# A change to a kernel

A Trainium2 kernel in raw Bass. Each change is traced through the code before it is run; then its result is given, and at the end why.

## The inputs

From the reference program:

~~~python
kernel_name = 'mk_adaln_attn_ffn_d1_seqx_r4_2ea6de'
~~~

The reference program's inputs, by name, type and shape:

~~~text
x: float32 [8, 256, 1024]
itok_B_0_23: int32 [8]
itok_B_3_7: int32 [8]
L0_cond_W: float32 [1024, 1024]
L0_cond_b: float32 [1024]
L0_cond_lora_As: float32 [32, 1024, 16]
L0_cond_lora_Bs: float32 [32, 16, 1024]
L0_attn_w_q: float32 [1024, 1024]
L0_attn_w_k: float32 [1024, 256]
L0_attn_w_v: float32 [1024, 256]
L0_attn_w_o: float32 [1024, 1024]
L0_cond2_weight: float32 [8, 1024, 1024]
L0_ffn_router_w: float32 [4, 1024]
L0_ffn_A: float32 [4, 16, 1024]
L0_ffn_B: float32 [4, 1024, 16]
~~~

## The kernel

This version passes the check below. Parts that the changes do not touch are left out, as marked.

~~~python
from contextlib import ExitStack
import numpy as np
import concourse.bass as bass
from concourse import mybir
P = 128
B, T, D = 8, 256, 1024
KT = D // P
H, G, HD = 32, 8, 32
HG = H // G
NKV = G * HD
NQKV = D + 2 * NKV
R = 16
LORA_SCALE = 2.0
E = 4
ER = E * R
EC = ER + E
FFN_SCALE = 4.0
T2 = 2 * T
PAIRS = B // 2
# ... lines 20 to 25 left out
AX = mybir.AxisListType
# ... lines 27 to 33 left out
def f(ap):
    return ap.bitcast(F32)
BASE = 16512
WQ = BASE
SMALL = WQ + NB * 2 * D * 4
R0 = SMALL + 1024
R1 = R0 + 32768
R2 = R1 + 22528
# ... lines 42 to 44 left out
    def at(name, shape, dt, offset):
        return nc.alloc_sbuf_tensor_at(name, shape, dt, offset=offset)
    return at
def fold_stage(nc, sem, at, ctx, wq, id_sb, idx_sb, ones, W, Wqkv, bias, lora_BT, ident, idx, idx2_sb, idx2,
               b_scratch, bb_scratch):
    st = Stage()
    w_hi, w_lo = at("w_hi", [P, KT, D], F32R, R0), at("w_lo", [P, KT, D], F32R, R1)
    w_raw = at("w_raw", [P, KT, D], F32, R1)
    q_hi, q_lo = at("q_hi", [P, KT, 512], F32R, R1 + 32768), at("q_lo", [P, KT, 512], F32R, R1 + 49152)
# ... lines 54 to 60 left out
    psF = ctx.enter_context(nc.psum_tensor("psF", [P, 8, 512], F32))
# ... lines 62 to 65 left out
    w_hi_done, w_lo_done = sem("w_hi_done"), sem("w_lo_done")
    q_hi_done, q_lo_done = sem("q_hi_done"), sem("q_lo_done")
# ... lines 68 to 78 left out
    def bank(j, m):
        return (m + 2 * j) % 8
# ... lines 81 to 142 left out
    def vector(dve, ahead):
# ... lines 144 to 146 left out
        def accumulate(j):
# ... lines 148 to 151 left out
            for k in range(KT):
                dve.wait_ge(q_lo_done, KT * j + k + 1)
                for part, q in enumerate((q_hi, q_lo)):
                    n = 2 * (KT * j + k) + part
                    if k == 0 and part == 0:
                        dve.tensor_scalar(acc[:], f(q[:, k]), bias_sb[:, k:k + 1], None, ALU.mult).then_inc(acc_done, 1)
                    else:
                        dve.wait_ge(acc_done, n)
                        dve.scalar_tensor_tensor(acc[:], f(q[:, k]), bias_sb[:, k:k + 1], acc[:],
                                                 ALU.mult, ALU.add).then_inc(acc_done, 1)
        for k in range(KT):
            split_q(0, k)
            dve.wait_ge(w_hi_done, k + 1)
            dve.tensor_tensor(w_lo[:, k], w_raw[:, k], f(w_hi[:, k]), ALU.subtract).then_inc(w_lo_done, 1)
        dve.wait_ge(bt_hi_done, 1)
        dve.tensor_tensor(by_batch(bt_lo[:]), bt_raw[:], by_batch(f(bt_hi[:])), ALU.subtract).then_inc(bt_lo_done, 1)
        dve.wait_ge(id_landed, 16)
        for j in range(CHUNKS):
# ... lines 170 to 172 left out
            for m in range(KT):
                dve.wait_ge(tile_hi, KT * j + m + 1)
                units, cols = slice(CB * j, CB * (j + 1)), slice(m * P, (m + 1) * P)
                dve.tensor_tensor(wq[:, units, 1, cols], psF[:, bank(j, m)].rearrange("p (u c) -> p u c", u=CB),
                                  f(wq[:, units, 0, cols]), ALU.subtract).then_inc(tile_lo, 1)
# ... lines 178 to 180 left out
            else:
                ahead(dve, True)
            dve.wait_ge(bp_hi_done, j + 1)
            dve.tensor_tensor(bp[:, 1], psF[:, bank(j, 0)], f(bp[:, 0]), ALU.subtract).then_inc(bp_done, 1)
            dve.wait_ge(brow_hi_done, j + 1)
# ... lines 186 to 193 stand in the diff
                for m in range(KT):
                    if j and k == 0:
                        if m < 6:
                            pe.wait_ge(tile_lo, KT * (j - 1) + m + 3)
                        elif m == 6:
# ... lines 199 to 201 left out
                    for i, (w, q) in enumerate(((w_hi, q_hi), (w_hi, q_lo), (w_lo, q_hi))):
                        mm = pe.matmul(psF[:, bank(j, m)], w[:, k, m * P:(m + 1) * P], q[:, k],
                                       start=(k == 0 and i == 0), stop=(k == KT - 1 and i == 2))
                    if k == KT - 1:
                        mm.then_inc(tile_done, 1)
                if j == CHUNKS - 1 and k < KT - 1:
                    mm.then_inc(w_used, 1)
# ... lines 209 to 211 left out
            for k in range(KT):
                for i, (b, q) in enumerate(((bt_hi, q_hi), (bt_hi, q_lo), (bt_lo, q_hi))):
                    mm = pe.matmul(psF[:, bank(j, 0)], b[:, k].rearrange("p b r -> p (b r)"), q[:, k],
                                   start=(k == 0 and i == 0), stop=(k == KT - 1 and i == 2))
                mm.then_inc(b_used, 1)
# ... lines 217 to 220 left out
            pe.matmul(psF[0:2, bank(j, 1)], ones[:, 0:2], acc[:], start=True, stop=True).then_inc(bias_done, 1)
    st.sync, st.gpsimd, st.scalar, st.vector, st.tensor = sync, gpsimd, scalar, vector, tensor
    return st
WORK = [
    ([], ["q2:0-4"]),
    (["v0"], ["q2:4-8"]),
# ... lines 227 to 231 left out
    (["q5:0-4"], ["q5:4-5"]),
    (["q5:5-8"], ["q6:0-2"]),
    (["q6:2-4"], ["q6:4-6"]),
    (["q6:6-8"], ["q7:0-3"]),
    (["q7:3-6"], ["q7:6-8"]),
    ([], ["+u"]),
    (["+k0:0-4"], ["+k0:4-8"]),
# ... lines 239 to 244 stand in the diff
ND = len(SEQ_DVE)
# ... lines 246 to 252 stand in the diff
        if p < PAIRS:
            yield p, u, first, end
def finished(n, part):
    return [(p, u) for p, u, _, end in work(n, part) if end == KT]
def evacuated(n, part):
    units = [(p, u) for p, u in finished(n, part) if u != "q7"]
    if part == 0 and n:
        units += [(p, u) for p, u in finished(n - 1, 1) if u == "q7"]
    return units
def unit(p, u):
    return NS * p + SEQ.index(u)
def dve_unit(p, u):
    return ND * p + SEQ_DVE.index(u)
def attend_stage(nc, sem, at, ctx, wq, id_sb, idx_sb, ones, nmax, nmax_parts, before, ahead, xT, lora_A, b_scratch,
                 bb_scratch, oT):
    KK = 2
    TILES = 4
    QS = 3
    st = Stage()
    x = at("x_hl", [P, KT, 2, T2], F32R, R0)
    x_raw = at("x_raw", [P, KT, 2, T2], F32, R0)
    p_sum = at("p_sum", [P, HG * T], F32, R1)
    a_stack = at("a_stack", [P, 2, KT, 4 * R], F32R, R1 + 8192)
    u_t = at("u_t", [32, T2], F32, R1 + 12288)
    a_raw = at("a_raw", [P, 2, KT, R], F32, R1 + 12288)
    u_stack = at("u_stack", [98, T2], F32R, R1 + 14336)
    b_stack = at("b_stack", [98, NQKV], F32R, R1 + 16384)
    k_stack = at("k_stack", [98, 2, G, T], F32R, R2)
    q_stack = at("q_stack", [98, QS, 2, HG, T], F32R, R2 + 16384)
    probs = at("probs", [P, KK, HG * T], F32, R2 + 40960)
    v_sb = at("v_sb", [P, 2, KK, G, HD], F32, R2 + 49152)
    nmax_rows = at("nmax_rows", [16, 2, P], F32, R2 + 53248)
    o_sb = at("o_sb", [P, 2, T], F32, R2 + 54272)
    rden = at("rden", [P, T], F32, R2 + 56320)
    psP = ctx.enter_context(nc.psum_tensor("psP", [P, 2, 512], F32))
    psS = ctx.enter_context(nc.psum_tensor("psS", [P, 2, 512], F32))
    psT = ctx.enter_context(nc.psum_tensor("psT", [P, 2, 512], F32))
    psO = ctx.enter_context(nc.psum_tensor("psO", [P, 2, T], F32))
    psM = ctx.enter_context(nc.psum_tensor("psM", [P, 512], F32))
# ... lines 292 to 296 left out
    proj_done, proj_act, proj_dve = sem("proj_done"), sem("proj_act"), sem("proj_dve")
# ... lines 298 to 300 left out
    s_done, s_max = sem("s_done"), sem("s_max")
    nmax_hi, nmax_lo = sem("nmax_hi"), sem("nmax_lo")
    turned, rows_done = sem("turned"), sem("rows_done")
    rows_landed = [sem(f"rows_landed{i}") for i in range(2)]
    st_done, exp_done = sem("st_done"), sem("exp_done")
    sum_done, pv_done, rden_done, o_copied = sem("sum_done"), sem("pv_done"), sem("rden_done"), sem("o_copied")
    o_stored = [sem(f"o_stored{i}") for i in range(2)]
    st.proj_done, st.proj_act, st.proj_dve, st.s_max = proj_done, proj_act, proj_dve, s_max
    st.exp_done, st.pv_done, st.o_copied, st.o_stored = exp_done, pv_done, o_copied, o_stored
# ... lines 310 to 314 left out
    def bank(p, u):
        return unit(p, u) % 2
# ... lines 317 to 330 left out
    def split_a_hi(act, p):
# ... lines 332 to 334 left out
        for c in range(2):
            ins = nc.scalar.activation(a_stack[:, c, :, c * R:(c + 1) * R], a_raw[:, c], ACT.Copy)
        ins.then_inc(a_hi_done, 1)
    def split_a_lo(dve, p):
        dve.wait_ge(a_hi_done, p + 1)
        for c in range(2):
            ins = dve.tensor_tensor(a_stack[:, c, :, (2 + c) * R:(3 + c) * R], a_raw[:, c],
# ... lines 342 to 356 left out
    def sync(sp):
        def load_b(p):
            if p:
                sp.wait_ge(proj_done, unit(p, "u"))
            for part, row in ((0, 0), (1, 32), (0, 64)):
                sp.dma_start(f(b_stack[row:row + 32]), b_scratch[part, 32 * p:32 * p + 32]).then_inc(b_landed, 16)
            sp.dma_start(f(b_stack[96:98]), bb_scratch).then_inc(b_landed, 16)
        def double(p, u):
            j = int(u[1:] or 0)
            if u[0] in "qk":
                sp.wait_ge(proj_act, unit(p, u) + 1)
# ... lines 368 to 370 left out
            elif u[0] == "k":
                sp.dma_start(f(k_stack[32:64, :, 4 * j:4 * j + 4]),
                             f(k_stack[0:32, :, 4 * j:4 * j + 4])).then_inc(k_dup[j], 16)
        def step(n):
            p, s = n // STEPS, n % STEPS
            more = n < N and p + 1 < PAIRS
            if 1 <= n <= N:
                _, _, c, slot = where(n - 1)
                sp.wait_ge(rows_done, n)
                for part in range(2):
                    sp.dma_start(f(q_stack[96 + part:97 + part, slot, c].rearrange("p h t -> p (h t)")),
                                 nmax_rows[8 * part:8 * part + 8, (n - 1) % 2]).then_inc(rows_landed[(n - 1) % 2], 16)
            for unit_ in evacuated(n, 0):
                double(*unit_)
            if n >= 3:
                po, go, co, _ = where(n - 3)
                sp.wait_ge(o_copied, n - 2)
                sp.dma_start(oT[2 * po + co, :, go], o_sb[:, (n - 3) % 2]).then_inc(o_stored[(n - 3) % 2], 16)
            if more:
                for k in {10: range(0, 3), 11: range(3, KT)}.get(s, ()):
                    load_x(sp, p + 1, k)
            for unit_ in evacuated(n, 1):
                double(*unit_)
            if more and s == 12:
                load_b(p + 1)
            ahead.sync(sp, n)
# ... lines 397 to 403 stand in the diff
    def gpsimd(pool):
        def load_a(p):
            for c in range(2):
                slot = pool.value_load(idx_sb[0:1, 2 * p + c:2 * p + c + 1], min_val=0, max_val=31)
                pool.dma_start(a_raw[:, c], lora_A[bass.ds(slot, 1)].rearrange("s p k r -> p (s k) r")
                               ).then_inc(a_landed, 16)
        pool.wait_ge(before.w_used, 6)
# ... lines 411 to 415 left out
        pool.wait_ge(before.bias_done, CHUNKS)
        pool.memset(f(k_stack[96:98]), 1.0).then_inc(filled, 1)
        for n in range(N):
            p, s = n // STEPS, n % STEPS
# ... lines 420 to 429 stand in the diff
            act.wait_ge(proj_done, unit(p, "u") + 1)
            nc.scalar.activation(u_t[:], psP[32:64, bank(p, "u")], ACT.Copy).then_inc(proj_act, 1)
            act.wait_ge(proj_dve, dve_unit(p, "u") + 1)
            nc.scalar.activation(u_stack[0:32], u_t[:], ACT.Copy, scale=LORA_SCALE).then_inc(u_hi_done, 1)
            act.wait_ge(u_hi_done, p + 1)
            nc.scalar.activation(u_stack[32:64], f(u_stack[0:32]), ACT.Copy).then_inc(u_dup_done, 1)
        def copy_heads(p, u, to):
            act.wait_ge(proj_done, unit(p, u) + 1)
            for h in range(HG):
                ins = nc.scalar.activation(to(h), both(psP[32 * h:32 * h + 32, bank(p, u)]), ACT.Copy)
                if h == 1:
                    ins.then_inc(half_hi, 1)
            ins.then_inc(proj_act, 1)
        def copy_k(p, j):
            if p:
                act.wait_ge(st_done, TILES * (STEPS * (p - 1) + 8 * (j + 1)))
            copy_heads(p, f"k{j}", lambda i: k_stack[0:32, :, 4 * j + i])
        def copy_q(p, g):
            slot, read_by = (G * p + g) % QS, 2 * (G * p + g - QS) + 1
            if read_by >= 0:
                act.wait_ge(st_done, TILES * (read_by + 1))
            copy_heads(p, f"q{g}", lambda h: q_stack[0:32, slot, :, h])
        def copy_v(p, t):
            c = t // 2
            act.wait_ge(proj_done, unit(p, f"v{t}") + 1)
            if p:
                act.wait_ge(pv_done, STEPS * p + c - 1)
            nc.scalar.activation(v_sb[:, c, t % 2], psP[:, bank(p, f"v{t}"), 0:NKV].rearrange("p (g d) -> p g d", g=G),
                                 ACT.Copy).then_inc(proj_act, 1)
# ... lines 459 to 463 left out
        def exp(n, i):
            act.wait_ge(st_done, TILES * n + i + 1)
            if i == 0 and n:
                act.wait_ge(pv_done, n)
            nc.scalar.activation(probs[:, i % 2, (i // 2) * 512:(i // 2 + 1) * 512], psT[:, i % 2],
                                 ACT.Exp, scale=ATT_SCALE).then_inc(exp_done, 1)
        def step(n):
            p, s = n // STEPS, n % STEPS
            more = n < N and p + 1 < PAIRS
            if 1 <= n <= N:
                act.wait_ge(turned, n)
                nc.scalar.activation(nmax_rows[:, (n - 1) % 2], psM[0:16, 0:P], ACT.Copy).then_inc(rows_done, 1)
            if more and s == 12:
                for k in (6, 7):
                    split_x_hi(act, p + 1, k)
            if 2 <= n <= N + 1:
                exp(n - 2, 0)
                exp(n - 2, 1)
            if more and s == 11:
                for k in range(3):
                    split_x_hi(act, p + 1, k)
            for unit_ in evacuated(n, 0):
                evacuate(*unit_)
            for unit_ in evacuated(n, 1):
                if unit_[1][0] == "v":
                    evacuate(*unit_)
            if 2 <= n <= N + 1:
                exp(n - 2, 2)
                exp(n - 2, 3)
            if more and s == 8:
                split_a_hi(act, p + 1)
            if more and s == 11:
                for k in range(3, 6):
                    split_x_hi(act, p + 1, k)
            for unit_ in evacuated(n, 1):
                if unit_[1][0] != "v":
# ... lines 500 to 506 stand in the diff
    def vector(dve):
        def lows(p, u, to, hi):
            for h in range(HG):
                if h == 0:
                    dve.wait_ge(half_hi, 10 * p + [v for v in SEQ if v[0] in "qk"].index(u) + 1)
                if h == 2:
                    dve.wait_ge(proj_act, unit(p, u) + 1)
                ins = dve.tensor_tensor(to(h), both(psP[32 * h:32 * h + 32, bank(p, u)]), f(hi(h)), ALU.subtract)
            ins.then_inc(proj_dve, 1)
        def evacuate(p, u):
            j = int(u[1:] or 0)
            if u == "u":
                dve.wait_ge(proj_act, unit(p, "u") + 1)
                dve.tensor_tensor(u_t[:], psP[0:32, bank(p, "u")], u_t[:], ALU.add).then_inc(proj_dve, 1)
                dve.wait_ge(u_hi_done, p + 1)
                dve.scalar_tensor_tensor(u_stack[64:96], u_t[:], LORA_SCALE, f(u_stack[0:32]),
                                         ALU.mult, ALU.subtract).then_inc(u_lo_done, 1)
            elif u[0] == "k":
                lows(p, u, lambda i: k_stack[64:96, :, 4 * j + i], lambda i: k_stack[0:32, :, 4 * j + i])
            elif u[0] == "q":
                slot = (G * p + j) % QS
                lows(p, u, lambda h: q_stack[32:64, slot, :, h], lambda h: q_stack[0:32, slot, :, h])
        def maxima(n, i):
            hp, qt = i // 2, i % 2
            dve.wait_ge(s_done, TILES * n + i + 1)
            dve.tensor_reduce(nmax[:, n % 2, 2 * hp:2 * hp + 2, qt], psS[:, i % 2].rearrange("p (h k) -> p h k", h=2),
                              AX.X, ALU.max, negate=True).then_inc(s_max, 1)
        def split_maxima(n):
            flat = nmax[:, n % 2].rearrange("p h q -> p (h q)")
            dve.wait_ge(s_max, TILES * (n + 1))
            dve.tensor_copy(nmax_parts[:, n % 2, 0:8], flat).then_inc(nmax_hi, 1)
            dve.wait_ge(nmax_hi, n + 1)
            dve.tensor_tensor(nmax_parts[:, n % 2, 8:16], flat, f(nmax_parts[:, n % 2, 0:8]),
                              ALU.subtract).then_inc(nmax_lo, 1)
        def normalise(n):
            dve.wait_ge(pv_done, n + 1)
# ... lines 543 to 546 left out
            dve.tensor_tensor(o_sb[:, n % 2], psO[:, 0], rden[:], ALU.mult).then_inc(o_copied, 1)
        def step(n):
            p, s = n // STEPS, n % STEPS
            more = n < N and p + 1 < PAIRS
            if n < N:
                maxima(n, 0)
                maxima(n, 1)
            if more and s == 12:
                for k in range(3, KT):
                    split_x_lo(dve, p + 1, k)
            for unit_ in evacuated(n - 1, 1) if n else []:
                if unit_[1] != "u":
                    evacuate(*unit_)
            ahead.vector(dve, n, 0)
            if n < N:
                maxima(n, 2)
                maxima(n, 3)
                split_maxima(n)
            if n >= 3:
                normalise(n - 3)
            if more and s == 8:
                split_a_lo(dve, p + 1)
            if more and s == 11:
                for k in range(3):
                    split_x_lo(dve, p + 1, k)
            for unit_ in evacuated(n, 0):
                evacuate(*unit_)
            for unit_ in evacuated(n, 1):
                if unit_[1] == "u":
# ... lines 576 to 582 stand in the diff
    def tensor(pe):
        def free(p, u):
            i = unit(p, u) - 2
            if i >= 0:
                pe.wait_ge(proj_act, i + 1)
                q, v = i // NS, SEQ[i % NS]
                if v in SEQ_DVE:
                    pe.wait_ge(proj_dve, dve_unit(q, v) + 1)
            else:
                pe.wait_ge(before.tile_lo, CHUNKS * KT)
        def project_u(p):
            free(p, "u")
            pe.wait_ge(a_lo_done, p + 1)
            out = psP[0:64, bank(p, "u")]
            for c in range(2):
                cols = slice(c * T, (c + 1) * T)
                for k in range(KT):
# ... lines 600 to 605 left out
                    if k:
                        mm = pe.matmul(out[:, cols], a_stack[:, c, k], x[:, k, 0, cols], start=False,
                                       stop=(k == KT - 1))
            mm.then_inc(proj_done, 1)
# ... lines 610 to 613 left out
        def project(p, u, first, end):
            if first == 0:
                free(p, u)
            i = BLOCKS.index(u)
            out = psP[:, bank(p, u)]
            for k in range(first, end):
                for n_, (w, part) in enumerate(((0, 0), (0, 1), (1, 0))):
                    mm = pe.matmul(out, wq[:, i, w, k * P:(k + 1) * P], x[:, k, part],
                                   start=(k == 0 and n_ == 0), stop=False)
                if u == "q7":
                    mm.then_inc(x_used, 1)
            if end == KT:
                if u == "k0":
                    low_rank_ready(p)
                pe.matmul(out, b_stack[:, i * P:(i + 1) * P], u_stack[:], start=False, stop=True).then_inc(proj_done, 1)
# ... lines 629 to 646 left out
        def scores(n, i):
            p, g, c, slot = where(n)
            hp, qt = i // 2, i % 2
# ... lines 650 to 656 left out
            if n or i >= 2:
                pe.wait_ge(s_max, TILES * n + i - 1)
            for j in range(2):
                mm = pe.matmul(psS[:, i % 2, j * T:(j + 1) * T], q_stack[0:96, slot, c, 2 * hp + j, qt * P:(qt + 1) * P],
                               k_stack[0:96, c, g], start=True, stop=True)
            mm.then_inc(s_done, 1)
        def scores_t(n, i):
            p, g, c, slot = where(n)
            hp, kt = i // 2, i % 2
            if i == 0:
                pe.wait_ge(rows_landed[n % 2], 32 * (n // 2 + 1))
            if n or i >= 2:
                pe.wait_ge(exp_done, TILES * n + i - 1)
            pe.matmul(psT[:, kt], k_stack[0:98, c, g, kt * P:(kt + 1) * P],
                      q_stack[0:98, slot, c, 2 * hp:2 * hp + 2].rearrange("p h t -> p (h t)"),
                      start=True, stop=True).then_inc(st_done, 1)
        def outputs(n):
            p, g, c, _ = where(n)
            pe.wait_ge(exp_done, TILES * (n + 1))
            if n:
                pe.wait_ge(o_copied, n)
            if g == 0:
                pe.wait_ge(proj_act, unit(p, f"v{2 * c + 1}") + 1)
            for kt in range(KK):
# ... lines 681 to 687 stand in the diff
        def turn(n):
            pe.wait_ge(nmax_lo, n + 1)
            pe.transpose(psM[0:16, 0:P], f(nmax_parts[:, n % 2]), id_sb[:]).then_inc(turned, 1)
        def step(n):
            if n < N:
                scores(n, 0)
                scores(n, 1)
            run_work(n, 0)
            if n >= 3:
                outputs(n - 3)
            if 1 <= n <= N:
                turn(n - 1)
            if 2 <= n <= N + 1:
                scores_t(n - 2, 0)
                scores_t(n - 2, 1)
            if n < N:
                scores(n, 2)
                scores(n, 3)
            run_work(n, 1)
            if 2 <= n <= N + 1:
                scores_t(n - 2, 2)
                scores_t(n - 2, 3)
# ... lines 710 to 716 stand in the diff
    st.sync, st.gpsimd, st.scalar, st.vector, st.tensor = sync, gpsimd, scalar, vector, tensor
    return st
def finish_stage(nc, sem, at, ctx, wq, id_sb, idx_sb, before, ahead, xT, oT, Wo, cond2, RA, ffn_B, outT):
# ... lines 720 to 747 stand in the diff
    psG = ctx.enter_context(nc.psum_tensor("psG", [P, 2, 512], F32))
    psY = ctx.enter_context(nc.psum_tensor("psY", [P, 2, 512], F32))
    psX = ctx.enter_context(nc.psum_tensor("psX", [P, 2, 512], F32))
    wo_landed = [sem(f"wo_landed{i}") for i in range(KT)]
    wo_hi_done, wo_lo_done = sem("wo_hi_done"), sem("wo_lo_done")
    const_landed, fb_landed = sem("const_landed"), sem("fb_landed")
# ... lines 754 to 756 left out
    cond_landed = [sem(f"cond_landed{i}") for i in range(RAW)]
    cond_hi_done, cond_lo_done, cond_used = sem("cond_hi_done"), sem("cond_lo_done"), sem("cond_used")
    ra_hi_done, ra_lo_done = sem("ra_hi_done"), sem("ra_lo_done")
    fb_hi_done, fb_lo_done = sem("fb_hi_done"), sem("fb_lo_done")
    g_copied = sem("g_copied")
# ... lines 762 to 764 left out
    shifted, gate_exp = sem("shifted"), sem("gate_exp")
    gated_done, gated_turned = sem("gated_done"), sem("gated_turned")
    gated_hi_done, gated_lo_done = sem("gated_hi_done"), sem("gated_lo_done")
    y_done, y_added = sem("y_done"), sem("y_added")
    stored = sem("stored")
    def o_part(c, part):
        return wq[:, 8 + 2 * c + part].rearrange("p w (k t) -> p (w k) t", t=T)
# ... lines 772 to 777 left out
    def load_x(sp, n):
        sp.dma_start(x_sb[:, n % 2], xT[n]).then_inc(x_landed[n % 2], 16)
    def ahead_sync(sp, n):
        s = n - LAST
# ... lines 782 to 801 stand in the diff
            sp.dma_start(fb_raw[ER * half:ER * (half + 1)], ffn_B).then_inc(fb_landed, 16)
        for s in before.o_stored:
            sp.wait_ge(s, 16 * N // 2)
        for n in range(B):
            if 2 <= n + 1 < B:
                load_o(sp, n + 1)
# ... lines 808 to 822 stand in the diff
        for n in range(B):
            load_cond(pool, n, range(RAW, KT) if n == 0 else range(KT))
    def scale_hi(act, n):
        act.wait_ge(o_landed[n % 2], 16 * (n // 2 + 1))
        nc.scalar.activation(o_part(n % 2, 0), o_land(n % 2), ACT.Copy).then_inc(o_hi_done, 1)
    def scale_lo(dve, n):
        dve.wait_ge(o_hi_done, n + 1)
        dve.tensor_tensor(o_part(n % 2, 1), o_land(n % 2), f(o_part(n % 2, 0)), ALU.subtract).then_inc(o_lo_done, 1)
    def residual(dve, n, m):
# ... lines 832 to 835 left out
        dve.tensor_tensor(x_sb[:, c, m], x_sb[:, c, m], psW[:, m % 2, 0:T], ALU.add).then_inc(x2_done, 1)
    def w_o_tile(pe, n, m, ks):
        out = psW[:, m % 2, 0:T]
        if ks[0] == 0:
            if n == 0 and m < 2:
                pe.wait_ge(wo_lo_done, KT)
                pe.wait_ge(o_lo_done, 1)
                pe.wait_ge(before.proj_act, PAIRS * NS)
                pe.wait_ge(before.proj_dve, PAIRS * ND)
            else:
                pe.wait_ge(x2_done, KT * n + m - 1)
        for k in ks:
            for i, (w, o) in enumerate(((0, 0), (0, 1), (1, 0))):
                mm = pe.matmul(out, wq[:, k, w, m * P:(m + 1) * P], o_part(n % 2, o)[:, k],
# ... lines 850 to 870 stand in the diff
            k = WO_SPLIT[s]
            pool.wait_ge(wo_hi_done, k + 1)
            pool.tensor_tensor(wq[:, k, 1], wo_raw[:, k, 1], f(wq[:, k, 0]), ALU.subtract).then_inc(wo_lo_done, 1)
        if s == 13:
            pool.wait_ge(before.proj_done, PAIRS * NS)
            load_cond(pool, 0, range(RAW))
    def ahead_tensor(pe, n, part):
# ... lines 878 to 908 stand in the diff
            if n == 0:
                act.wait_ge(fb_landed, 32)
                nc.scalar.activation(fb_stack[:], fb_raw[:], ACT.Copy).then_inc(fb_hi_done, 1)
            act.wait_ge(cond_used, KT * (n + 1))
            nc.scalar.activation(g_sb[:], psG[0:EC].rearrange("p a b -> p (a b)"), ACT.Copy).then_inc(g_copied, 1)
            if n + 1 < B:
                cond_row(KT * (n + 1))
                cond_row(KT * (n + 1) + 1)
        act.wait_ge(before.pv_done, N)
        act.wait_ge(before.o_copied, N)
        for n in range(B):
            batch(n)
        gates(B)
# ... lines 922 to 960 stand in the diff
                                     ALU.mult, ALU.subtract).then_inc(gated_lo_done, 1)
        def turn_copies(n):
            for half in range(2):
                dve.wait_ge(gt_done, 2 * n + half + 1)
                dve.tensor_copy(g_t[:, 4 * half:4 * half + 4],
                                psX[:, half, 0:4 * EC].rearrange("p (k e) -> p k e", k=4)).then_inc(gt_copied, 1)
        def add_y(n, j):
            c = (n - 1) % 2
            dve.wait_ge(y_done, YT * (n - 1) + j + 1)
# ... lines 970 to 995 stand in the diff
                        gated_part(n)
                    if m in (2, 3):
                        add_y(n, 2 * (m - 2))
                        add_y(n, 2 * (m - 2) + 1)
                if m == 6 and n + 1 < B:
                    scale_lo(dve, n + 1)
                if m == 6 and n == 0:
                    dve.wait_ge(fb_hi_done, 1)
                    dve.tensor_tensor(fb_stack[ER:P], fb_raw[ER:P], f(fb_stack[ER:P]),
                                      ALU.subtract).then_inc(fb_lo_done, 1)
            if n + 1 < B:
                cond_row(KT * (n + 1))
                cond_row(KT * (n + 1) + 1)
        for n in range(B):
            batch(n)
        gates(B)
        gated_part(B)
# ... lines 1013 to 1031 stand in the diff
            pe.wait_ge(g_copied, n + 1)
            for half in range(2):
                for k in range(4):
                    kk = 4 * half + k
                    mm = pe.transpose(psX[:, half, k * EC:(k + 1) * EC], g_sb[:, kk * P:(kk + 1) * P],
                                      id_sb[0:EC, 0:EC])
                mm.then_inc(gt_done, 1)
        def middle(n):
            pe.wait_ge(gt_copied, 2 * n + 2)
            for t in range(2):
                for k in range(KT):
                    if t == 0 and k == KT - 1:
                        pe.wait_ge(x2_done, KT * (n + 1))
                    mm = pe.matmul(psX[:, 0, t * EC:(t + 1) * EC], x_sb[:, n % 2, k, t * P:(t + 1) * P], g_t[:, k],
                                   start=(k == 0), stop=(k == KT - 1))
            mm.then_inc(mid_done, 1)
        def turn_gated(n):
            pe.wait_ge(gated_done, n)
            for t in range(2):
                mm = pe.transpose(psX[:, 1, t * P:(t + 1) * P], gated[:, t], id_sb[:])
            mm.then_inc(gated_turned, 1)
        def y_tile(n, j):
# ... lines 1054 to 1057 left out
            if j >= 2 or n > 1:
                pe.wait_ge(y_added, YT * (n - 1) + j - 1)
            for m in (2 * j, 2 * j + 1):
                for i, g in enumerate((gated_hi, gated_lo)):
                    mm = pe.matmul(psY[:, j % 2, (m % 2) * T:(m % 2 + 1) * T], fb_stack[:, m * P:(m + 1) * P], g[:],
# ... lines 1063 to 1070 stand in the diff
            middle(0)
        def batch(n):
            pe.wait_ge(o_lo_done, n + 1)
            for m in range(KT):
                if m == 7:
                    w_o_tile(pe, n, m, range(4))
                    turn_g(n)
                    w_o_tile(pe, n, m, range(4, KT))
# ... lines 1079 to 1085 stand in the diff
                    y_tile(n, 2 * (m - 2))
                    y_tile(n, 2 * (m - 2) + 1)
            middle(n)
        first()
        for n in range(1, B):
            batch(n)
        turn_gated(B)
        for j in range(YT):
            y_tile(B, j)
# ... lines 1095 to 1098 left out
_INS = ["xT", "itok_A", "itok_C", "W", "bias", "lora_A", "lora_BT", "Wqkv", "Wo", "cond2", "RA", "ffn_B", "ident"]
def build(nc, a, outT):
    oT = nc.dram_tensor("o_scratch", (B, P, G, T), F32).ap()
    b_scratch = nc.dram_tensor("b_scratch", (2, P, NQKV), F32).ap()
    bb_scratch = nc.dram_tensor("bb_scratch", (2, NQKV), F32).ap()
    with ExitStack() as outer:
        def sem(name):
            return outer.enter_context(nc.semaphore(name))
        at = placer(nc)
        wq = at("wq", [P, NB, 2, D], F32R, WQ)
        id_sb = at("id_sb", [P, P], F32, SMALL)
        idx_a, idx_c = at("idx_a", [1, B], I32, SMALL + 512), at("idx_c", [1, B], I32, SMALL + 544)
# ... lines 1111 to 1149 left out
def kernel(x, itok_B_0_23, itok_B_3_7, L0_cond_W, L0_cond_b, L0_cond_lora_As, L0_cond_lora_Bs, L0_attn_w_q,
# ... lines 1151 to 1169 left out
        "RA": tiles(np.concatenate([np.asarray(L0_ffn_A).reshape(ER, D), np.asarray(L0_ffn_router_w)], axis=0).T),
# ... lines 1171 to 1179 left out
    outT = nc.dram_tensor("outT", (B, P, KT, T), F32, kind="ExternalOutput").ap()
# ... lines 1181 to 1184 left out
~~~

## The check

Each version is built for the chip and then run in the instruction-level simulator with its race detector on. The run must end, and the outputs must be finite and agree with the reference within bounds. A version can fail by a data race, a semaphore race, a deadlock, NaN or inf, wrong values, a read of memory that it has not written, or a refusal by the build. The simulator fills memory that was never written with NaN and refuses most reads of bytes that still belong to an earlier tile.

## Change 1, to the kernel above

~~~diff
--- before.py
+++ after.py
@@ -186,8 +186,22 @@
             dve.scalar_tensor_tensor(brow[:], f(brow[:]), id_sb[0:2, 1:2], psF[0:2, bank(j, 1)],
                                      ALU.mult, ALU.subtract).then_inc(brow_done, 1)
     def tensor(pe):
+        def first_row_tile():
+            for i, (w, q) in enumerate(((w_hi, q_hi), (w_hi, q_lo), (w_lo, q_hi))):
+                if i == 0:
+                    pe.wait_ge(w_hi_done, 1)
+                    pe.wait_ge(q_hi_done, 1)
+                elif i == 1:
+                    pe.wait_ge(q_lo_done, 1)
+                else:
+                    pe.wait_ge(w_lo_done, 1)
+                for m in range(KT):
+                    pe.matmul(psF[:, bank(0, m)], w[:, 0, m * P:(m + 1) * P], q[:, 0], start=(i == 0), stop=False)
         for j in range(CHUNKS):
             for k in range(KT):
+                if j == 0 and k == 0:
+                    first_row_tile()
+                    continue
                 if j == 0:
                     pe.wait_ge(w_lo_done, k + 1)
                 pe.wait_ge(q_lo_done, KT * j + k + 1)
@@ -239,6 +253,7 @@
     (["+q0:0-4"], ["+q0:4-8"]),
     (["+q1:0-4"], ["+q1:4-8"]),
 ]
+FIRST = {0: (["q1"], ["v0"]), 1: (["q2:0-4"], ["q2:4-8"])}
 SEQ = ["u", "k0", "q0", "q1", "v0", "q2", "v1", "v2", "v3", "q3", "k1", "q4", "q5", "q6", "q7"]
 NS = len(SEQ)
 SEQ_DVE = [u for u in SEQ if u[0] != "v"]
@@ -246,7 +261,7 @@
 STEPS = 2 * G
 N = PAIRS * STEPS
 def work(n, part):
-    for w in WORK[n % STEPS][part] if n < N else []:
+    for w in FIRST.get(n, WORK[n % STEPS])[part] if n < N else []:
         p = n // STEPS + (w[0] == "+")
         u, _, ks = w.lstrip("+").partition(":")
         first, end = (int(v) for v in ks.split("-")) if ks else (0, KT)
@@ -397,7 +412,7 @@
         sp.wait_ge(before.bp_stored, 32 * CHUNKS)
         sp.wait_ge(before.brow_stored, 16 * CHUNKS)
         load_b(0)
-        for u in ("k0", "q0", "q1"):
+        for u in ("k0", "q0"):
             double(0, u)
         for n in range(N + 3):
             step(n)
@@ -420,10 +435,12 @@
             if s == 2 and p + 1 < PAIRS:
                 pool.wait_ge(u_lo_done, p + 1)
                 load_a(p + 1)
-            pool.wait_ge(exp_done, TILES * (n + 1))
-            if n:
-                pool.wait_ge(pv_done, n)
-            pool.tensor_tensor(p_sum[:], probs[:, 0], probs[:, 1], ALU.add).then_inc(sum_done, 1)
+            for hp in range(2):
+                pool.wait_ge(exp_done, TILES * n + 2 * hp + 2)
+                if n and hp == 0:
+                    pool.wait_ge(pv_done, n)
+                heads = slice(hp * T2, (hp + 1) * T2)
+                pool.tensor_tensor(p_sum[:, heads], probs[:, 0, heads], probs[:, 1, heads], ALU.add).then_inc(sum_done, 1)
             ahead.gpsimd(pool, n + 2)
     def scalar(act):
         def copy_u(p):
@@ -500,7 +517,7 @@
                     evacuate(*unit_)
             ahead.scalar(act, n)
         act.wait_ge(filled, 3)
-        for u in ("u", "k0", "q0", "q1"):
+        for u in ("u", "k0", "q0"):
             evacuate(0, u)
         for n in range(N + 3):
             step(n)
@@ -576,7 +593,7 @@
                     evacuate(*unit_)
             ahead.vector(dve, n, 1)
         dve.wait_ge(filled, 3)
-        for u in ("u", "k0", "q0", "q1"):
+        for u in ("u", "k0", "q0"):
             evacuate(0, u)
         for n in range(N + 3):
             step(n)
@@ -681,7 +698,7 @@
                 for h in range(HG):
                     pe.matmul(psO[HD * h:HD * h + HD, 0], v_sb[:, c, kt, g], probs[:, kt, h * T:(h + 1) * T],
                               start=(kt == 0), stop=(kt == KK - 1))
-            pe.wait_ge(sum_done, n + 1)
+            pe.wait_ge(sum_done, 2 * (n + 1))
             for h in range(HG):
                 mm = pe.matmul(psO[HD * h:HD * h + HD, 1], ones[:], p_sum[:, h * T:(h + 1) * T], start=True, stop=True)
             mm.then_inc(pv_done, 1)
@@ -710,7 +727,6 @@
         project_u(0)
         project(0, "k0", 0, KT)
         project(0, "q0", 0, KT)
-        project(0, "q1", 0, KT)
         for n in range(N + 3):
             step(n)
     st.ahead_sync, st.ahead_scalar, st.ahead_vector = ahead_sync, ahead_scalar, ahead_vector
@@ -720,28 +736,31 @@
     RAW, SPLIT = 4, 2
     ROWS_AT = [[0], [1], [2], [3], [4], [5], [6, 7], []]
     YT = KT // 2
-    CH = 16
+    CH = 11
     LAST = N - STEPS
+    ROWS_SPLIT = {15: [0, 1], 16: [2], 17: [3, 4], 18: [5]}
+    ROWS_MULT = {(16, 1): 0, (17, 0): 1, (17, 1): 2, (18, 0): 3, (18, 1): 4}
     WO_LOAD = {2: [0], 3: [1], 4: [2], 5: [3, 4], 6: [5], 7: [6], 8: [7]}
     WO_FREE = ["q1", "q1", "q1", "q2", "v3", "v3", "q3", "k1"]
     WO_SPLIT = {4 + k: k for k in range(KT)}
-    FIRST_TILES = {(14 + m // 2, m % 2): m for m in range(KT)}
+    FIRST_TILES = {(13 + m // 2, m % 2): m for m in range(KT)}
     st = Stage()
     wo_raw = at("wo_raw", [P, KT, 2, D], F32, WQ)
     o_raw = at("o_raw", [P, 2, 2, KT, T], F32, WQ + KT * 2 * D * 4)
     ra_raw = at("ra_raw", [P, KT, EC], F32, R0)
     ra_hi, ra_lo = at("ra_hi", [P, KT, EC], F32R, R0 + 2176), at("ra_lo", [P, KT, EC], F32R, R0 + 4352)
     x_sb = at("x_sb", [P, 2, KT, T], F32, R0 + 8192)
-    cond_raw = at("cond_raw", [P, RAW, D], F32, R1 + 4096)
-    cond_hi, cond_lo = at("cond_hi", [P, SPLIT, D], F32R, R2), at("cond_lo", [P, SPLIT, D], F32R, R2 + 8192)
+    cond_raw, cond_lo = at("cond_raw", [P, RAW, D], F32, R1 + 4096), at("cond_lo", [P, RAW, D], F32R, R1 + 4096)
+    cond_hi = at("cond_hi", [P, SPLIT, D], F32R, R0 + 24576)
     g_sb = at("g_sb", [EC, D], F32, R2 + 32768)
     fb_raw = at("fb_raw", [P, D], F32, R2 + 36864)
     fb_stack = at("fb_stack", [P, D], F32R, R2 + 40960)
     g_t = at("g_t", [P, KT, EC], F32, R2 + 45056)
     mid = at("mid", [P, 2, EC], F32, R2 + 47232)
-    rank0, rank, beats, gate = (at(name, [P, 2, E], F32, R2 + 47776 + 32 * i)
-                                for i, name in enumerate(("rank0", "rank", "beats", "gate")))
-    top, gsum = at("top", [P, 2], F32, R2 + 47904), at("gsum", [P, 2], F32, R2 + 47936)
+    shift, gate, losses = (at(name, [P, 2, E], F32, R2 + 51040 + 32 * i) for i, name in enumerate(("shift", "gate", "losses")))
+    top, gsum = (at(name, [P, 2], F32, R2 + 51136 + 32 * i) for i, name in enumerate(("top", "gsum")))
+    wins, chosen = at("wins", [P, 2, E - 1], F32, R2 + 51200), at("chosen", [P, E], F32, R2 + 51232)
+    beats, later = at("beats", [P, 2, E - 1, E], F32, R2 + 51264), at("later", [P, E - 1, E], F32, R2 + 51360)
     gated = at("gated", [P, 2, P], F32, R2 + 47968)
     gated_hi, gated_lo = at("gated_hi", [P, T], F32R, R2 + 48992), at("gated_lo", [P, T], F32R, R2 + 50016)
     psW = ctx.enter_context(nc.psum_tensor("psW", [P, 2, 512], F32))
@@ -782,20 +801,23 @@
         for k in WO_LOAD.get(s, ()):
             sp.wait_ge(before.proj_done, unit(PAIRS - 1, WO_FREE[k]) + 1)
             sp.dma_start(wo_raw[:, k, 1], Wo[k * P:(k + 1) * P]).then_inc(wo_landed[k], 16)
-        if s == 12:
-            sp.wait_ge(before.proj_done, PAIRS * NS)
+        if s == 9:
+            sp.wait_ge(before.proj_done, unit(PAIRS - 1, "q5") + 1)
             for i in range(2):
                 sp.wait_ge(before.o_stored[i], 16 * G)
             load_o(sp, 0)
+        if s == 12:
+            sp.wait_ge(before.proj_done, PAIRS * NS)
             load_x(sp, 0)
+            sp.dma_start(ra_raw[:], RA).then_inc(const_landed, 16)
         if s == 13:
-            sp.dma_start(ra_raw[:], RA).then_inc(const_landed, 16)
             load_x(sp, 1)
             load_o(sp, 1)
     def sync(sp):
         def store(n):
-            sp.wait_ge(y_added, YT * (n + 1))
-            sp.dma_start(outT[n], x_sb[:, n % 2]).then_inc(stored, 16)
+            for j in range(YT):
+                sp.wait_ge(y_added, YT * n + j + 1)
+                sp.dma_start(outT[n, :, 2 * j:2 * j + 2], x_sb[:, n % 2, 2 * j:2 * j + 2]).then_inc(stored, 16)
         sp.wait_ge(before.pv_done, N)
         sp.wait_ge(before.o_copied, N)
         for half in range(2):
@@ -808,15 +830,15 @@
             if n:
                 store(n - 1)
                 if n + 1 < B:
-                    sp.wait_ge(stored, 16 * n)
+                    sp.wait_ge(stored, 16 * YT * n)
                     load_x(sp, n + 1)
         store(B - 1)
-        sp.wait_ge(stored, 16 * B)
+        sp.wait_ge(stored, 16 * YT * B)
     def load_cond(pool, n, ks):
         slot = pool.value_load(idx_sb[0:1, n:n + 1], min_val=0, max_val=7)
         for k in ks:
             if KT * n + k >= RAW:
-                pool.wait_ge(cond_lo_done, KT * n + k - RAW + 1)
+                pool.wait_ge(cond_used, KT * n + k - RAW + 1)
             pool.dma_start(cond_raw[:, k % RAW], cond2[bass.ds(slot, 1), k].rearrange("s p d -> (s p) d")
                            ).then_inc(cond_landed[k % RAW], 16)
     def gpsimd(pool):
@@ -850,21 +872,56 @@
                                start=(k == 0 and i == 0), stop=(k == KT - 1 and i == 2))
         if ks[-1] == KT - 1:
             mm.then_inc(wo_done, 1)
+    def cond_row_hi(act, r):
+        act.wait_ge(cond_landed[r % RAW], 16 * (r // RAW + 1))
+        if r >= SPLIT:
+            act.wait_ge(cond_used, r - SPLIT + 1)
+        nc.scalar.activation(cond_hi[:, r % SPLIT], cond_raw[:, r % RAW], ACT.Copy).then_inc(cond_hi_done, 1)
+    def cond_row_lo(dve, r):
+        dve.wait_ge(cond_hi_done, r + 1)
+        dve.tensor_tensor(cond_lo[:, r % RAW], cond_raw[:, r % RAW], f(cond_hi[:, r % SPLIT]),
+                          ALU.subtract).then_inc(cond_lo_done, 1)
+    def cond_row(pe, n, k):
+        r = KT * n + k
+        pe.wait_ge(cond_lo_done, r + 1)
+        if k == 0:
+            if n == 0:
+                pe.wait_ge(ra_lo_done, 1)
+                pe.wait_ge(before.s_max, 4 * N)
+            else:
+                pe.wait_ge(g_copied, n)
+        for i, (a, w) in enumerate(((ra_hi, cond_hi[:, r % SPLIT]), (ra_hi, cond_lo[:, r % RAW]),
+                                    (ra_lo, cond_hi[:, r % SPLIT]))):
+            for half in range(2):
+                mm = pe.matmul(psG[0:EC, half], a[:, k], w[:, half * 512:(half + 1) * 512],
+                               start=(k == 0 and i == 0), stop=(k == KT - 1 and i == 2))
+        mm.then_inc(cond_used, 1)
     def ahead_scalar(act, n):
         s = n - LAST
         if s in WO_SPLIT:
             k = WO_SPLIT[s]
             act.wait_ge(wo_landed[k], 16)
             nc.scalar.activation(wq[:, k, 0], wo_raw[:, k, 1], ACT.Copy).then_inc(wo_hi_done, 1)
-        if s == 13:
+        if s == 11:
             scale_hi(act, 0)
+        if s == 14:
+            act.wait_ge(const_landed, 16)
+            nc.scalar.activation(ra_hi[:], ra_raw[:], ACT.Copy).then_inc(ra_hi_done, 1)
+        for r in ROWS_SPLIT.get(s, ()):
+            cond_row_hi(act, r)
     def ahead_vector(dve, n, part):
         s = n - LAST
-        if part == 1 and s == 13:
+        if part == 1 and s == 12:
             scale_lo(dve, 0)
         m = FIRST_TILES.get((s, 0) if part else (s - 1, 1))
         if m is not None:
             residual(dve, 0, m)
+        if part == 1 and s == 14:
+            dve.wait_ge(ra_hi_done, 1)
+            dve.tensor_tensor(ra_lo[:], ra_raw[:], f(ra_hi[:]), ALU.subtract).then_inc(ra_lo_done, 1)
+        if part == 1:
+            for r in ROWS_SPLIT.get(s, ()):
+                cond_row_lo(dve, r)
     def ahead_gpsimd(pool, n):
         s = n - LAST
         if s in WO_SPLIT:
@@ -878,31 +935,25 @@
         m = FIRST_TILES.get((n - LAST, part))
         if m is not None:
             w_o_tile(pe, 0, m, range(KT))
+        k = ROWS_MULT.get((n - LAST, part))
+        if k is not None:
+            cond_row(pe, 0, k)
     def scalar(act):
         def cond_row(r):
-            act.wait_ge(cond_landed[r % RAW], 16 * (r // RAW + 1))
-            if r >= SPLIT:
-                act.wait_ge(cond_used, r - SPLIT + 1)
-            nc.scalar.activation(cond_hi[:, r % SPLIT], cond_raw[:, r % RAW], ACT.Copy).then_inc(cond_hi_done, 1)
+            cond_row_hi(act, r)
         def gates(n):
             act.wait_ge(shifted, n)
-            nc.scalar.activation(gate[:], beats[:], ACT.Exp).then_inc(gate_exp, 1)
+            nc.scalar.activation(gate[:], shift[:], ACT.Exp).then_inc(gate_exp, 1)
         def gated_part(n):
             act.wait_ge(gated_turned, n)
             nc.scalar.activation(gated_hi[:], psX[:, 1, 0:T], ACT.Copy, scale=FFN_SCALE).then_inc(gated_hi_done, 1)
         def batch(n):
-            if n == 0:
-                act.wait_ge(const_landed, 16)
-                nc.scalar.activation(ra_hi[:], ra_raw[:], ACT.Copy).then_inc(ra_hi_done, 1)
-                cond_row(0)
-                cond_row(1)
-            else:
+            if n:
                 gates(n)
-            cond_row(KT * n + 2)
-            cond_row(KT * n + 3)
-            if n:
+                cond_row(KT * n + 2)
+                cond_row(KT * n + 3)
                 gated_part(n)
-            for k in (4, 5, 6, 7):
+            for k in (4, 5, 6, 7) if n else (6, 7):
                 cond_row(KT * n + k)
             if n + 1 < B:
                 scale_hi(act, n + 1)
@@ -922,39 +973,40 @@
         gated_part(B)
     def vector(dve):
         def cond_row(r):
-            dve.wait_ge(cond_hi_done, r + 1)
-            dve.tensor_tensor(cond_lo[:, r % SPLIT], cond_raw[:, r % RAW], f(cond_hi[:, r % SPLIT]),
-                              ALU.subtract).then_inc(cond_lo_done, 1)
+            cond_row_lo(dve, r)
         def gates(n):
             done = [0]
             def step(ins):
                 done[0] += 1
                 ins.then_inc(chain, 1)
                 dve.wait_ge(chain, CH * (n - 1) + done[0] + 1)
+            def wide(ap):
+                return ap.unsqueeze(2).to_broadcast([P, 2, E])
             dve.wait_ge(mid_done, n)
             step(dve.tensor_copy(mid[:], psX[:, 0, 0:2 * EC].rearrange("p (t e) -> p t e", t=2)))
             logit = mid[:, :, ER:EC]
             step(dve.tensor_reduce(top[:], logit, AX.X, ALU.max))
-            for t in range(2):
-                ins = dve.tensor_scalar(beats[:, t], logit[:, t], top[:, t:t + 1], None, ALU.subtract)
-            ins.then_inc(shifted, 1)
+            dve.tensor_tensor(shift[:], logit, wide(top[:]), ALU.subtract).then_inc(shifted, 1)
+            for i in range(E - 1):
+                ins = dve.tensor_tensor(beats[:, :, i], logit[:, :, i:i + 1].to_broadcast([P, 2, E]), logit, ALU.is_ge)
+            step(ins)
+            step(dve.tensor_tensor(beats[:], beats[:], later[:].unsqueeze(1).to_broadcast([P, 2, E - 1, E]), ALU.mult))
+            dve.tensor_reduce(wins[:], beats[:], AX.X, ALU.add)
+            step(dve.tensor_reduce(losses[:], beats[:].rearrange("p t i j -> p t j i"), AX.X, ALU.add))
+            step(dve.tensor_tensor(losses[:, :, 0:E - 1], losses[:, :, 0:E - 1], wins[:], ALU.subtract))
+            step(dve.tensor_tensor(losses[:], losses[:], chosen[:].unsqueeze(1).to_broadcast([P, 2, E]), ALU.is_lt))
             dve.wait_ge(gate_exp, n)
-            for d in range(1, E):
-                step(dve.tensor_tensor(beats[:, :, 0:E - d], logit[:, :, d:E], logit[:, :, 0:E - d], ALU.is_gt))
-                if d == 1:
-                    step(dve.tensor_copy(rank[:], rank0[:]))
-                step(dve.tensor_tensor(rank[:, :, 0:E - d], rank[:, :, 0:E - d], beats[:, :, 0:E - d], ALU.add))
-                step(dve.tensor_tensor(rank[:, :, d:E], rank[:, :, d:E], beats[:, :, 0:E - d], ALU.subtract))
-            step(dve.scalar_tensor_tensor(gate[:], rank[:], 1.5, gate[:], ALU.is_lt, ALU.mult))
+            step(dve.tensor_tensor(gate[:], gate[:], losses[:], ALU.mult))
             step(dve.tensor_reduce(gsum[:], gate[:], AX.X, ALU.add))
             step(dve.reciprocal(gsum[:], gsum[:]))
+            step(dve.tensor_tensor(gate[:], gate[:], wide(gsum[:]), ALU.mult))
             for t in range(2):
-                for e in range(E):
-                    ins = dve.tensor_scalar(gated[:, t, e * R:(e + 1) * R], mid[:, t, e * R:(e + 1) * R],
-                                            gate[:, t, e:e + 1], gsum[:, t:t + 1], ALU.mult, ALU.mult)
-            step(ins)
+                for copy in range(2):
+                    ins = dve.tensor_tensor(gated[:, t, copy * ER:(copy + 1) * ER].rearrange("p (e r) -> p e r", e=E),
+                                            mid[:, t, 0:ER].rearrange("p (e r) -> p e r", e=E),
+                                            gate[:, t].unsqueeze(2).to_broadcast([P, E, R]), ALU.mult)
             assert done[0] == CH
-            dve.tensor_copy(gated[:, :, ER:2 * ER], gated[:, :, 0:ER]).then_inc(gated_done, 1)
+            ins.then_inc(gated_done, 1)
         def gated_part(n):
             dve.wait_ge(gated_hi_done, n)
             dve.scalar_tensor_tensor(gated_lo[:], psX[:, 1, 0:T], FFN_SCALE, f(gated_hi[:]),
@@ -970,26 +1022,24 @@
             dve.tensor_tensor(x_sb[:, c, 2 * j:2 * j + 2], x_sb[:, c, 2 * j:2 * j + 2],
                               psY[:, j % 2].rearrange("p (m t) -> p m t", m=2), ALU.add).then_inc(y_added, 1)
         def batch(n):
-            if n == 0:
-                dve.wait_ge(ra_hi_done, 1)
-                dve.tensor_tensor(ra_lo[:], ra_raw[:], f(ra_hi[:]), ALU.subtract).then_inc(ra_lo_done, 1)
-                cond_row(0)
-                cond_row(1)
-            else:
+            if n:
                 gates(n)
             for m in range(KT):
                 if m == 7 and n:
                     turn_copies(n)
                 if n:
                     residual(dve, n, m)
-                if m < 6:
+                if m < 6 and (n or m >= 4):
                     cond_row(KT * n + m + 2)
                 if m == 7 and n == 0:
                     turn_copies(n)
                 if n == 0:
                     if m == 1:
                         for e in range(E):
-                            ins = dve.memset(rank0[:, :, e:e + 1], float(e))
+                            ins = dve.memset(chosen[:, e:e + 1], e - 1.5)
+                        for i in range(E - 1):
+                            dve.memset(later[:, i, 0:i + 1], 0.0)
+                            ins = dve.memset(later[:, i, i + 1:E], 1.0)
                         ins.then_inc(chain, 1)
                 else:
                     if m == 1:
@@ -1013,19 +1063,6 @@
         for j in range(YT):
             add_y(B, j)
     def tensor(pe):
-        def cond_row(n, k):
-            pe.wait_ge(cond_lo_done, KT * n + k + 1)
-            if k == 0:
-                if n == 0:
-                    pe.wait_ge(ra_lo_done, 1)
-                    pe.wait_ge(before.s_max, 4 * N)
-                else:
-                    pe.wait_ge(g_copied, n)
-            for i, (a, w) in enumerate(((ra_hi, cond_hi), (ra_hi, cond_lo), (ra_lo, cond_hi))):
-                for half in range(2):
-                    mm = pe.matmul(psG[0:EC, half], a[:, k], w[:, k % SPLIT, half * 512:(half + 1) * 512],
-                                   start=(k == 0 and i == 0), stop=(k == KT - 1 and i == 2))
-            mm.then_inc(cond_used, 1)
         def turn_g(n):
             if n == 0:
                 pe.wait_ge(before.o_copied, N)
@@ -1063,8 +1100,8 @@
                                    start=(i == 0), stop=(i == 1))
             mm.then_inc(y_done, 1)
         def first():
-            for k in range(KT):
-                cond_row(0, k)
+            for k in (5, 6, 7):
+                cond_row(pe, 0, k)
             pe.wait_ge(o_lo_done, 2)
             w_o_tile(pe, 1, 0, range(KT))
             turn_g(0)
@@ -1079,7 +1116,7 @@
                 elif n > 1 or m:
                     w_o_tile(pe, n, m, range(KT))
                 for k in ROWS_AT[m]:
-                    cond_row(n, k)
+                    cond_row(pe, n, k)
                 if m == 1:
                     turn_gated(n)
                 if m in (2, 3):
~~~

### Trace

1. The diff, in order.
 - Fold: `first_row_tile` replaces trip j=0, k=0; psF banks 0-7, waits on w_hi/q_hi/q_lo/w_lo.
 - `FIRST` moves q1 and v0 into step 0 for pair 0; three prologues and the PE prologue drop q1.
 - Pool sums in halves; `sum_done` doubles.
 - Finish: `CH`, row tables, `FIRST_TILES` one step earlier, cond_lo in place over cond_raw, cond_hi in R0, small gate tiles at R2+51040.
 - load_o and ra loads move; `store` is split by j; `load_cond` waits `cond_used`.
 - Cond rows 0-5 move into the ahead functions; the gates are rewritten; row k=5,6,7 remain in `first`.

2. Fold. For i=0 the PE waits `w_hi_done` 1 and `q_hi_done` 1, for i=1 `q_lo_done` 1, for i=2 `w_lo_done` 1. Each of banks 0-7 gets one start at i=0, then k=1..7 with start false, stop at k=7. Does `continue` skip a needed increment? `tile_done` needs k=7 and `w_used` needs j=2 (6 < KT-1), so neither applies at k=0. The skipped `if j and k == 0` waits need j>0. One group per bank; closes.

3. Projection order. SEQ is u,k0,q0,q1,v0,q2; new work is step 0: q1 | v0, step 1: q2:0-4 | q2:4-8, the same order, so `unit` counts hold. q1 at bank 1 waits for k0's evacuation (`proj_act` 2); v0 at bank 0 waits for q0 (`proj_act` 3 and DVE); q2 at bank 1 waits for q1, which DVE evacuates at the end of step 0 through `evacuated(0, 0)`. ACT does q1 then v0 in step 0. SP doubles q1 in step 0. `half_hi` index of q1 stays third. Before it evacuates q1, DVE's step 0 needs only the scores(0,0..3), all issued by PE before q2. No cycle. Step 2 is the first reader of q1 if g follows n//2; the scores' wait lines are left out.

4. Half sums. `exp` i=0,1 write probs[:,0/1, 0:512]; i=2,3 write 512:1024. Pool waits 4n+2 and then 4n+4, matching heads 0:512 and 512:1024. For n=0: 2, 4; n=63: 254, 256. PE waits `2 * (n + 1)`, 128 at the last. The p_sum overwrite is held by `pv_done` n before the first half, and the second follows it. ACT's overwrite of probs waits for pv_done, which follows both sums. Holds.

5. Space and lifetimes. cond_raw/cond_lo are R1+4096..20480, above p_sum (R1..4096). cond_hi is R0+24576..32768, directly after x_sb (R0+8192..24576). Its bytes belonged to x_hl; the first cond load waits `before.proj_done` 60, and ACT waits for that load. Small tiles: shift 51040, gate 51072, losses 51104, top 51136, gsum 51168, wins 51200..51224, chosen 51232..51248, beats 51264..51360, later 51360..51408. They start where gated_lo ends (50016+1024) and lie on v_sb (49152..53248). Could the memsets hit v_sb while PE reads it? DVE has passed `normalise(63)`, which waits `pv_done` 64. Closed.

6. In-place cond_lo. ACT reads cond_raw, then DVE waits `cond_hi_done` r+1 and overwrites it; PE reads after `cond_lo_done`; Pool reloads slot r%4 after `cond_used` r-3, meaning PE finished row r-4. ACT's cond_hi slot reuse waits `cond_used` r-1. All three orders are present.

7. Row schedule, a possible deadlock. LAST=48, steps reach s=18.
 - ACT and DVE split rows 0,1 at s=15; loads were issued by Pool at s=13. PE row 0 at (16,1) waits `s_max` 256, last raised in step 63, so psG may take psS's banks.
 - ACT row 2 at s=16 needs `cond_used` 1: row 0 at (16,1).
 - ACT rows 3,4 at s=17 need 2 and 3: PE rows 1,2 at (17,0),(17,1). Row 4 also needs `cond_landed[0]` 32, whose load comes only after Pool's attend loop ends. Pool's sum 63 needs `exp_done` 256, which ACT raises earlier in step 65, and `pv_done` 63, from outputs(62) in PE step 65. The row 4 load needs `cond_used` 1. No cycle.
 - PE row 3 at (18,0) and row 4 at (18,1) need DVE's s=17 work; DVE there needs ACT, `wo_done` 8 from (16,1), `o_stored` and pv_done 63. ACT row 5 at s=18 needs 4. Then ACT rows 6,7 need 5 and 6: row 4 and the first row of `first`. DVE does 6 and 7 at m=4,5. All eight rows occur once on each engine.

8. Earlier tiles. q7 ends at (11,1), is evacuated by ACT and DVE in step 12; tile 0 at (13,0) waits `proj_act` 60, `proj_dve`, `o_lo_done` 1 (DVE s=12) and `wo_lo_done` 8 (splits s=4..11). Tile 2 at (14,0) waits x2_done 1, from DVE's residual at s=13 part 1; tile 3 waits 2, from s=14 part 0. Tile 7 at (16,1) is added at s=17 part 0. x load at s=12 precedes. Is o's landing at s=9 safe? It lies within blocks 8,9 of wq; `BLOCKS` and `o_land` are left out. Wo rows 0-7 follow q1..k1 in `WO_FREE`, leaving q4..q7 for 8-11, which agrees with a wait on q5. Pair 0's outputs are stored: 8 per parity, 128.

9. ra moves: loaded at s=12 after `proj_done` 60 into R0, split at s=14, and row 0 waits `ra_lo_done`. Good.

10. Stores. y slices 2j:2j+2 wait `y_added` 4n+j+1. Four DMAs share `stored`, but each gating wait is the total issued, 64n and finally 512; the partial counts are never used. The Trainium skill's DMA page warns about partial counts from DMAs sharing a semaphore; a wait for the full total avoids that.

11. Gates. Steps with `step`: mid, top, beats, mask, losses, minus wins, is_lt, gate*losses, gsum, reciprocal, gate*gsum: 11 = `CH`. The memset's increment supplies the +1. Wins has no increment, yet the next DVE op's step follows it; the Trainium skill gives VectorE a strict FIFO queue. Values: rank j = losses[j] + (3-j) - wins[j]; rank < 1.5 becomes losses-wins < j-1.5, the `chosen` value e-1.5; j=3 has no wins. Ties go to the earlier index by is_ge, as the old is_gt rank did. `later` rows 0..2 are fully written: 0:i+1 and i+1:4. Operands have at most three free dims.

12. Does ACT overwrite gate while DVE reads it? ACT waits `shifted` n, issued after the previous batch's DVE reads. Shift's overwrite in the next batch follows `gate_exp` n. gated is rewritten only after `mid_done` n, which PE raises after turn_gated(n-1). Closed.

13. Weighing: no fault was found. The riskiest access is the in-place cond_lo with row 4's load in step 65, closed by `pool.wait_ge(cond_used, KT * n + k - RAW + 1)` and the cycle check in step 7. Remaining doubt sits in left-out lines. The forecast is a pass.

Verdict before the run: it passes the check (chance of passing: 84 in 100).

### Result

The version failed with a data race.

~~~text
PsumBankConflict: PSUM bank conflict (core 0): PE WRITE(psM) and the earlier Activation READ(psM) both use PSUM bank 7, partitions 0-31, and nothing orders them: the earlier instruction is Activation instruction #90 and engine PE is only synchronized with Activation instructions through #89.
Prior Instruction I-1999 : ACT Activation wait:S[turned]>=1 out=[dt.float32@nmax_rows_81_set:[[256, 16], [1, 128]]] in=[dt.float32@psM_set:[[512, 16], [1, 128]], 0, 1, 0] func=ActivationFunctionType.Copy  update:S[rows_done]++1
Current Instruction I-6603 :  PE Matmult wait:S[nmax_lo]>=2 out=[dt.float32@psM_set:[[512, 16], [1, 128]]] in=[dt.float32@id_sb_50_set:[[128, 128], [1, 128]], dt.float32@nmax_parts_55_set+16:[[32, 128], [1, 16]]] start_tensor_calc=True stop_tensor_calc=True is_transpose=True tile_size=(128, 32) tile_position=(0, 0)  update:S[turned]++1
~~~

## Trying a fix

The message sets the PE transpose of `turn(1)` (`nmax_lo` >= 2) against the Activation copy of `psM` into `nmax_rows` that waited `turned` >= 1. PE knows Activation only through #89; the copy is #90. `turn` waits only for `nmax_lo`, which DVE raises without that copy. From PE step 3 on, `outputs(n - 3)` covers it: `exp_done` 4(n-2) is raised in Activation step n-1, behind its copy. Step 2 has no outputs. Formerly v0 was evacuated in Activation step 1 behind the copy, and v1's `free` in step 2 likely waited for it; that work line is left out. `FIRST` moves v0 to step 0, before the copy. The repair must order each transpose after the preceding copy. `rows_done` counts exactly those, so waiting in `turn` keeps `FIRST`.

~~~diff
--- before.py
+++ after.py
@@ -705,4 +705,6 @@
         def turn(n):
             pe.wait_ge(nmax_lo, n + 1)
+            if n:
+                pe.wait_ge(rows_done, n)
             pe.transpose(psM[0:16, 0:P], f(nmax_parts[:, n % 2]), id_sb[:]).then_inc(turned, 1)
         def step(n):
~~~

The transpose of `turn(n)` now follows copy n, which is the read of transpose n-1, for every n from 1 to 63. Activation raises that count at the start of its step n, needing only `turned` n and work PE issued by step n-1, so PE in step n+1 closes no cycle. SP's waits on `rows_done` stay valid, since one engine raises it in order. The remaining risk is a second ordering that `FIRST` or the finish-stage moves removed and this race hid. Chance of passing: 85 in 100.

The patched version passed the check.

The run confirms that the added wait removes the reported race and that no deadlock or second fault follows in the check; the patched version was not run on a chip. It cures the fault. From `turn(2)` on the order already existed, so only the second transpose gains one. Nothing of the change is given up. The account of `v1` rests on a left-out line. The forecast's "needing only" is too narrow: `copy_u` also waits for `proj_dve`.

## Why change 1 failed

The rule is that a PE write into a PSUM bank and quadrant must be ordered after the other engine's last read of it, for instance by a wait that implies that this read is complete. `turn` had no such wait of its own. Before the change it likely borrowed one from the projection work.

A chip is exposed too (not run): the PSUM page of the Trainium skill says that a TensorE write and a ScalarE read of one bank and quadrant at once raise `PSUM_COLLISION` and can return wrong data. A late copy could also take the next maxima. Whether they overlap depends on timing.

The trace in hindsight. The forecast was wrong. Step 3 is where the fault was missed, by what it left out. It worked through `FIRST` and traced the `psP` banks, `proj_act` counts and cycles, but treated the move of `v0` as a matter of projection order alone. It never asked which other accesses had leaned on `v0`'s evacuation. No step visited `psM`, `turned` or `rows_done`. Step 13 was wrong to find no fault and to leave the remaining doubt to left-out lines: `turn` and the Activation copy of `psM` are both printed, and `turn` waits only for `nmax_lo`. The patched version states the missing order in `turn` itself, so it no longer depends on where a work unit stands.

Step 11 rested the unincremented `wins` write on strict FIFO together with the next op's `step`; strict FIFO alone is issue order and not a completion guarantee. The VectorE page of the Trainium skill says the pipeline drain does not make a read-after-write safe. What helps there is the intervening `losses` reduction, whose completion `step` waits for; that page reports one intervening op as enough in its measurements.

To carry over. When a change moves a work unit to an earlier step, list the waits on that unit's semaphore and check which unrelated accesses they also ordered, above all a PSUM bank reused by PE with no wait on its reader, in the first trips before the steady-state waits begin.
